# A change to a kernel

A Trainium2 kernel in Tile for eight cores. Each change is traced through the code before it is run; then its result is given, and at the end why.

## The inputs

From the reference program:

~~~python
kernel_name = 'mk_adj_resnorm_d4_adj_r2_62e921'
~~~

The reference program's inputs, by name, type and shape, before any split over the cores:

~~~text
x: bfloat16 [64, 128, 128]
adj: bfloat16 [64, 128, 128]
L0_gnn_Wq: bfloat16 [128, 128]
L0_gnn_Wk: bfloat16 [128, 128]
L0_gnn_Wv: bfloat16 [128, 128]
L1_gnn_W_l: bfloat16 [128, 128]
L1_gnn_W_r: bfloat16 [128, 128]
L1_gnn_w_attn: bfloat16 [16]
L2_gnn_W1: bfloat16 [256, 128]
L2_gnn_b1: bfloat16 [128]
L2_gnn_W2: bfloat16 [128, 128]
L2_gnn_b2: bfloat16 [128]
L2_gnn_gamma: bfloat16 [128]
L2_gnn_beta: bfloat16 [128]
L3_gnn_weight: bfloat16 [128, 128]
L3_gnn_bias: bfloat16 [128]
~~~

## The kernel

This version passes the check below.

~~~python
import numpy as np
import concourse.bass as bass
from concourse import mybir
from concourse.kernels.custom_comms.mesh import tile_mesh_allgather_device
FP32 = mybir.dt.float32
BF16 = mybir.dt.bfloat16
FP16 = mybir.dt.float16
AF = mybir.ActivationFunctionType
ALU = mybir.AluOpType
AX = mybir.AxisListType
G = 8
P = 128
NCH = 10
E = NCH * P
PIECES = [(0, 512), (512, 512), (1024, 256)]
BIG = -1.0e30
EPS = 1e-5
SLOPE = 0.2
def input_shard_spec():
    ax = ("core_a", "core_b", "hbm")
    return {"x": (ax, None, None), "adj": (ax, None, None)}
def kernel(tc, ins, outs):
    nc = tc.nc
    out = outs[0]
    nc.scalar.preload_act_table_set("natural_log_exp_and_others")
    with (
        tc.sbuf_pool(name="const", bufs=1) as cp,
        tc.sbuf_pool(name="keep", bufs=1) as kp,
        tc.psum_pool(name="psz", bufs=3) as psz,
        tc.psum_pool(name="psc", bufs=3) as psc,
        tc.psum_pool(name="psm", bufs=2) as psm,
    ):
      x4 = kp.tile([P, G, P], BF16, name="x4")
      with tc.sbuf_pool(name="work", bufs=2) as wp, tc.sbuf_pool(name="big", bufs=1) as bp, tc.sbuf_pool(name="w3", bufs=3) as w3, tc.sbuf_pool(name="w4", bufs=4) as w4:
        X = kp.tile([P, G, P], BF16, name="X")
        A = kp.tile([P, G, P], BF16, name="A")
        adj = ins["adj"].rearrange("g i j -> i g j")
        xin = ins["x"].rearrange("g n h -> n g h")
        nc.sync.dma_start(out=A[:, 0:4, :], in_=adj[:, 0:4, :])
        nc.scalar.dma_start(out=X[:, 0:4, :], in_=xin[:, 0:4, :])
        nc.sync.dma_start(out=A[:, 4:8, :], in_=adj[:, 4:8, :])
        nc.scalar.dma_start(out=X[:, 4:8, :], in_=xin[:, 4:8, :])
        def load(name, shape, src, eng):
            t = cp.tile(shape, BF16, name=name)
            eng.dma_start(out=t[:], in_=src)
            return t
        Wq = load("Wq", [P, P], ins["L0_gnn_Wq"][:, :], nc.sync)
        Wk = load("Wk", [P, P], ins["L0_gnn_Wk"][:, :], nc.sync)
        Wv = load("Wv", [P, P], ins["L0_gnn_Wv"][:, :], nc.sync)
        Wl = load("Wl", [P, P], ins["L1_gnn_W_l"][:, :], nc.gpsimd)
        Wr = load("Wr", [P, P], ins["L1_gnn_W_r"][:, :], nc.gpsimd)
        W1 = load("W1", [P, 2, P], ins["L2_gnn_W1"].rearrange("(a h) k -> h a k", a=2), nc.gpsimd)
        W2 = load("W2", [P, P], ins["L2_gnn_W2"][:, :], nc.gpsimd)
        W3 = load("W3", [P, P], ins["L3_gnn_weight"][:, :], nc.gpsimd)
        cols = cp.tile([P, 8], BF16, name="cols")
        for k, nm in enumerate(["L2_gnn_b1", "L2_gnn_b2", "L2_gnn_gamma", "L2_gnn_beta", "L3_gnn_bias"]):
            nc.gpsimd.dma_start(out=cols[:, k : k + 1], in_=ins[nm][:].unsqueeze(1))
        wa = ins["L1_gnn_w_attn"]
        for h in range(8):
            nc.sync.dma_start(out=cols[16 * h : 16 * h + 16, 5:6], in_=wa[:].unsqueeze(1))
        ones = cp.tile([P, P], BF16, name="ones")
        nc.vector.memset(ones[:], 1.0)
        ident = cp.tile([P, P], BF16, name="ident")
        nc.gpsimd.affine_select(out=ident[:], in_=ones[:], pattern=[[-1, P]], compare_op=ALU.is_equal, fill=0.0, base=0, channel_multiplier=1)
        U = cp.tile([P, P], BF16, name="U")
        nc.gpsimd.affine_select(out=U[:], in_=ones[:], pattern=[[1, P]], compare_op=ALU.is_gt, fill=0.0, base=0, channel_multiplier=-1)
        C = cp.tile([P, P], BF16, name="C")
        nc.vector.tensor_scalar(out=C[:], in0=ident[:], scalar1=-1.0 / P, scalar2=None, op0=ALU.add)
        iota = cp.tile([P, E + 2], FP16, name="iota")
        nc.gpsimd.iota(iota[:], pattern=[[1, E + 2]], base=0, channel_multiplier=0, allow_small_or_imprecise_dtypes=True)
        icol = cp.tile([P, 1], BF16, name="icol")
        nc.gpsimd.iota(icol[:], pattern=[[1, 1]], base=1, channel_multiplier=1, allow_small_or_imprecise_dtypes=True)
        negbig = cp.tile([P, 32], BF16, name="negbig")
        nc.vector.memset(negbig[:], BIG)
        epsc = cp.tile([P, 1], FP32, name="epsc")
        nc.vector.memset(epsc[:], EPS)
        ones16 = cp.tile([P, 1], BF16, name="ones16")
        nc.vector.memset(ones16[:], 1.0)
        def mm(o, l, r, start=True, stop=True, **kw):
            nc.tensor.matmul(o, lhsT=l, rhs=r, start=start, stop=stop, **kw)
        wps = psz.tile([P, 512], FP32, name="z")
        mm(wps[:, 0:128], Wq[:], Wk[:])
        mm(wps[:, 128:256], Wv[:], C[:])
        mm(wps[:, 256:384], Wl[:], ident[:])
        mm(wps[:, 384:512], Wr[:], ident[:])
        Mqk = cp.tile([P, P], BF16, name="Mqk")
        nc.vector.tensor_copy(out=Mqk[:], in_=wps[:, 0:128])
        WvTC = cp.tile([P, P], BF16, name="WvTC")
        nc.vector.tensor_copy(out=WvTC[:], in_=wps[:, 128:256])
        WlrT = cp.tile([P, 2, P], BF16, name="WlrT")
        nc.vector.tensor_copy(out=WlrT[:].rearrange("p a b -> p (a b)"), in_=wps[:, 256:512])
        def center_rows(name, W):
            m = cp.tile([P, 1], FP32, name=name + "m")
            nc.vector.tensor_reduce(out=m[:], in_=W[:], axis=AX.X, op=ALU.add)
            nc.vector.tensor_scalar(out=m[:], in0=m[:], scalar1=1.0 / P, scalar2=None, op0=ALU.mult)
            t = cp.tile([P, P], BF16, name=name)
            nc.vector.tensor_scalar(out=t[:], in0=W[:], scalar1=m[:], scalar2=None, op0=ALU.subtract)
            return t
        W2c = center_rows("W2c", W2)
        W3c = center_rows("W3c", W3)
        colsf = cp.tile([P, 8], FP32, name="colsf")
        nc.vector.tensor_copy(out=colsf[:, 0:6], in_=cols[:, 0:6])
        gC = cp.tile([P, P], BF16, name="gC")
        nc.vector.tensor_scalar(out=gC[:], in0=C[:], scalar1=colsf[:, 2:3], scalar2=None, op0=ALU.mult)
        rps = psz.tile([P, 512], FP32, name="z")
        mm(rps[:, 384:385], C[:], cols[:, 1:2])
        b2c = cp.tile([P, 1], FP32, name="b2c")
        nc.vector.tensor_copy(out=b2c[:], in_=rps[:, 384:385])
        bg = cp.tile([P, 2], BF16, name="bg")
        nc.vector.tensor_copy(out=bg[:, 0:1], in_=cols[:, 3:4])
        nc.vector.tensor_tensor(out=bg[:, 1:2], in0=b2c[:], in1=colsf[:, 2:3], op=ALU.mult)
        mm(rps[0:2, 0:128], bg[:], C[:])
        mm(rps[0:1, 128:256], cols[:, 4:5], C[:])
        rows2 = cp.tile([2, P], BF16, name="rows2")
        nc.vector.tensor_copy(out=rows2[:], in_=rps[0:2, 0:128])
        biasC = cp.tile([1, P], BF16, name="biasC")
        nc.vector.tensor_copy(out=biasC[:], in_=rps[0:1, 128:256])
        b1row = cp.tile([1, 2, P], BF16, name="b1row")
        nc.vector.memset(b1row[:], 0.0)
        nc.gpsimd.dma_start(out=b1row[:, 0, :], in_=ins["L2_gnn_b1"][:].unsqueeze(0))
        wblk = cp.tile([P, 32], BF16, name="wblk")
        blk = cp.tile([P, 32], BF16, name="blk")
        nc.gpsimd.affine_select(out=blk[:], in_=ones[:, 0:32], pattern=[[-16, 32]], compare_op=ALU.is_ge, fill=0.0, base=0, channel_multiplier=1)
        nc.gpsimd.affine_select(out=blk[:], in_=blk[:], pattern=[[16, 32]], compare_op=ALU.is_ge, fill=0.0, base=15, channel_multiplier=-1)
        nc.vector.tensor_scalar(out=wblk[:], in0=blk[:], scalar1=colsf[:, 5:6], scalar2=None, op0=ALU.mult)
        wblk8 = cp.tile([P, 32], BF16, name="wblk8")
        nc.vector.tensor_scalar(out=wblk8[:], in0=wblk[:], scalar1=1.0 - SLOPE, scalar2=None, op0=ALU.mult)
        slps = psm.tile([P, 512], FP32, name="m")
        mm(slps[:, 0:32], Wl[:], wblk[:])
        Wsl = cp.tile([P, 32], BF16, name="Wsl")
        nc.vector.tensor_scalar(out=Wsl[:], in0=slps[:, 0:32], scalar1=SLOPE, scalar2=None, op0=ALU.mult)
        deg = cp.tile([P, G], FP32, name="deg")
        degb = cp.tile([P, G], BF16, name="degb")
        lo = cp.tile([P, G], FP32, name="lo")
        hi = cp.tile([P, G], FP32, name="hi")
        him1 = cp.tile([P, G], FP32, name="him1")
        half = cp.tile([P, G], FP32, name="half")
        nmid = cp.tile([P, G], FP32, name="nmid")
        dn = cp.tile([P, G], FP32, name="dn")
        one_c = cp.tile([P, 1], FP32, name="one_c")
        nc.vector.memset(one_c[:], 1.0)
        R = kp.tile([P, G, P], FP16, name="R")
        x1 = kp.tile([P, G, P], BF16, name="x1")
        x2 = kp.tile([P, G, P], BF16, name="x2")
        x3 = kp.tile([P, G, P], BF16, name="x3")
        AnT = kp.tile([P, G, P], BF16, name="AnT")
        SI, SJ, SIT = [None] * G, [None] * G, [None] * G
        scale = float(P) ** -0.5
        def ztile():
            return psz.tile([P, 4, P], FP32, name="z")
        def flat(ap):
            return ap.rearrange("p a b -> p (a b)")
        def evac(eng, o, i):
            if eng == "act":
                nc.scalar.copy(out=o, in_=i)
            else:
                nc.vector.tensor_copy(out=o, in_=i)
        def rsqrt_act(t, src, n, bias):
            nc.scalar.activation(out=t, in_=src, func=AF.Ln, bias=bias, scale=1.0 / n)
            nc.scalar.activation(out=t, in_=t, func=AF.Exp, scale=-0.5)
        def layernorm_rows(y, dst):
            sq = wp.tile([P, 4, P], BF16, name="sq")
            nc.scalar.activation(out=sq[:], in_=y, func=AF.Square)
            ss = wp.tile([P, 4], FP32, name="ss")
            nc.vector.tensor_reduce(out=ss[:], in_=sq[:], axis=AX.X, op=ALU.add)
            rsqrt_act(ss[:], ss[:], P, epsc[:])
            nc.vector.tensor_tensor(out=dst, in0=y, in1=ss[:].unsqueeze(2).to_broadcast([P, 4, P]), op=ALU.mult)
        def transpose4(src, name):
            ps = psm.tile([P, 4, P], BF16, name="m")
            for k in range(4):
                nc.tensor.transpose(ps[:, k, :], src[:, k, :], ident[:])
            t = wp.tile([P, 4, P], BF16, name=name)
            evac("act", t[:], ps[:])
            return t
        def degrees(q):
            s = slice(4 * q, 4 * q + 4)
            nc.vector.tensor_reduce(out=deg[:, s], in_=A[:, s, :], axis=AX.X, op=ALU.add)
            nc.vector.tensor_copy(out=degb[:, s], in_=deg[:, s])
            lops = psm.tile([P, 512], FP32, name="m")
            mm(lops[:, 0:4], U[:], degb[:, s])
            nc.vector.tensor_copy(out=lo[:, s], in_=lops[:, 0:4])
            nc.vector.tensor_tensor(out=hi[:, s], in0=lo[:, s], in1=deg[:, s], op=ALU.add)
            nc.vector.tensor_scalar(out=him1[:, s], in0=hi[:, s], scalar1=-1.0, scalar2=None, op0=ALU.add)
            if q == 0:
                nc.vector.tensor_scalar(out=half[:, s], in0=deg[:, s], scalar1=0.5, scalar2=None, op0=ALU.mult)
                nc.vector.scalar_tensor_tensor(out=nmid[:, s], in0=lo[:, s], scalar=-1.0, in1=half[:, s], op0=ALU.mult, op1=ALU.subtract)
                nc.vector.tensor_scalar(out=nmid[:, s], in0=nmid[:, s], scalar1=0.5, scalar2=None, op0=ALU.add)
            nc.scalar.activation(out=dn[:, s], in_=deg[:, s], func=AF.Ln, bias=one_c[:], scale=1.0)
            nc.scalar.activation(out=dn[:, s], in_=dn[:, s], func=AF.Exp, scale=-0.5)
        def structure(g):
            t = wp.tile([P, E], FP16, name="sit_t")
            si = kp.tile([P, E], BF16, name=f"SI{g}")
            if g < 4:
                nc.scalar.activation(out=t[:], in_=iota[:, 0:E], func=AF.Abs, bias=nmid[:, g : g + 1])
                nc.vector.tensor_scalar(out=si[:], in0=t[:], scalar1=half[:, g : g + 1], scalar2=None, op0=ALU.is_lt)
            else:
                nc.vector.tensor_scalar(out=t[:], in0=iota[:, 0:E], scalar1=lo[:, g : g + 1], scalar2=him1[:, g : g + 1], op0=ALU.max, op1=ALU.min)
                nc.vector.tensor_tensor(out=si[:], in0=t[:], in1=iota[:, 0:E], op=ALU.is_equal)
            cum = wp.tile([P, P], FP16, name="cum")
            nc.vector.tensor_tensor_scan(out=cum[:], data0=A[:, g, :], data1=A[:, g, :], initial=lo[:, g : g + 1], op0=ALU.add, op1=ALU.bypass)
            nc.vector.tensor_tensor(out=R[:, g, :], in0=cum[:], in1=A[:, g, :], op=ALU.mult)
            yield
            sj = kp.tile([P, E], BF16, name=f"SJ{g}")
            for (o, w) in PIECES:
                ps = flat(ztile()[:])
                mm(ps[:, 0:w], R[:, g, :], si[:, o : o + w])
                nc.vector.tensor_tensor(out=sj[:, o : o + w], in0=ps[:, 0:w], in1=iota[:, o + 1 : o + w + 1], op=ALU.is_equal)
                yield
            SI[g], SJ[g] = si, sj
            sit = kp.tile([P, NCH, P], BF16, name=f"SIT{g}")
            if g in (0, 1):
                for (c0, n) in [(0, 8), (8, 2)]:
                    ps = psm.tile([P, 8, P], BF16, name="m")
                    for c in range(n):
                        nc.tensor.transpose(ps[:, c, :], si[:, (c0 + c) * P : (c0 + c + 1) * P], ident[:])
                    evac("act", sit[:, c0 : c0 + n, :], ps[:, 0:n, :])
            else:
                ie = psm.tile([P, 512], FP32, name="m")
                for c in range(NCH):
                    mm(ie[:, c : c + 1], si[:, c * P : (c + 1) * P], icol[:])
                ies = kp.tile([P, NCH], FP32, name=f"ies{g}")
                nc.scalar.copy(out=ies[:], in_=ie[:, 0:NCH])
                for c in range(NCH):
                    nc.gpsimd.tensor_scalar(out=sit[:, c, :], in0=iota[:, 1 : P + 1], scalar1=ies[:, c : c + 1], scalar2=None, op0=ALU.is_equal)
            SIT[g] = sit
            yield
        def layer0(q):
            g0 = 4 * q
            mbias = wp.tile([P, 4, P], BF16, name="mbias")
            nc.vector.tensor_scalar(out=mbias[:], in0=A[:, g0 : g0 + 4, :], scalar1=0.0, scalar2=BIG, op0=ALU.is_equal, op1=ALU.mult)
            xT = transpose4(X[:, g0 : g0 + 4, :], "xT")
            yield
            tps = ztile()
            mm(flat(tps[:]), Mqk[:], flat(xT[:]))
            TT = wp.tile([P, 4, P], BF16, name="TT")
            evac("act", TT[:], tps[:])
            yield
            lps = ztile()
            for k in range(4):
                mm(lps[:, k, :], TT[:, k, :], xT[:, k, :])
            em = wp.tile([P, 4, P], FP32, name="em")
            nc.vector.scalar_tensor_tensor(out=em[:], in0=lps[:], scalar=scale, in1=mbias[:], op0=ALU.mult, op1=ALU.add)
            mx = wp.tile([P, 4], FP32, name="mx")
            nc.vector.tensor_reduce(out=mx[:], in_=em[:], axis=AX.X, op=ALU.max, negate=True)
            yield
            pe = wp.tile([P, 4, P], BF16, name="pe")
            sm = wp.tile([P, 4], FP32, name="sm")
            for k in range(4):
                nc.scalar.activation(out=pe[:, k, :], in_=em[:, k, :], func=AF.Exp, bias=mx[:, k : k + 1], accum_out=sm[:, k : k + 1])
            nc.vector.reciprocal(out=sm[:], in_=sm[:])
            yield
            pr = wp.tile([P, 4, P], BF16, name="pr")
            for k in range(4):
                nc.vector.scalar_tensor_tensor(out=pr[:, k, :], in0=pe[:, k, :], scalar=sm[:, k : k + 1], in1=A[:, g0 + k, :], op0=ALU.mult, op1=ALU.add)
            yield
            pT = transpose4(pr, "pT")
            yield
            px = ztile()
            for k in range(4):
                mm(px[:, k, :], X[:, g0 + k, :], pT[:, k, :])
            pxT = wp.tile([P, 4, P], BF16, name="pxT")
            evac("act", pxT[:], px[:])
            yield
            y = ztile()
            for k in range(4):
                mm(y[:, k, :], pxT[:, k, :], WvTC[:], True, False)
                mm(y[:, k, :], xT[:, k, :], C[:], False, True)
            layernorm_rows(y[:], x1[:, g0 : g0 + 4, :])
            yield
        def layer1(q):
            g0 = 4 * q
            xT = transpose4(x1[:, g0 : g0 + 4, :], "x1T")
            yield
            Glr = wp.tile([P, 4, 2, P], BF16, name="Glr")
            for k2 in range(2):
                ps = psz.tile([P, 2, 2, P], FP32, name="z")
                for k in range(2):
                    mm(flat(ps[:, k]), xT[:, 2 * k2 + k, :], flat(WlrT[:]))
                evac("act", Glr[:, 2 * k2 : 2 * k2 + 2], ps[:])
                yield
            sl_ps = psm.tile([P, 4, 32], FP32, name="m")
            for k in range(4):
                mm(sl_ps[:, k, :], xT[:, k, :], Wsl[:])
            sl = wp.tile([P, 4, 32], BF16, name="sl")
            evac("act", sl[:], sl_ps[:])
            reset = bp.tile([P, E + 1], BF16, name="reset")
            hies = []
            for k in range(4):
                hie = w4.tile([P, E + 2], BF16, name="hie")
                nc.vector.tensor_scalar(out=hie[:], in0=iota[:], scalar1=hi[:, g0 + k : g0 + k + 1], scalar2=None, op0=ALU.is_equal)
                hies.append(hie)
            yield
            for (o, w) in [(0, 512), (512, 512), (1024, 257)]:
                ps = psm.tile([P, 512], FP32, name="m")
                for k in range(4):
                    mm(ps[32 * k : 32 * k + 32, 0:w], negbig[:], hies[k][:, o : o + w], tile_position=(0, 32 * k))
                evac("act", reset[:, o : o + w], ps[:, 0:w])
                yield
            mrun = bp.tile([P, E], FP32, name="mrun")
            scs = [psc.tile([P, 512], FP32, name="sc") for _ in range(3)]
            pend = None
            def score(args):
                sc, k, o, w, lz = args
                mm(sc[32 * k : 32 * k + 32, 0:w], sl[:, k, :], SJ[g0 + k][:, o : o + w], True, False, tile_position=(0, 32 * k))
                mm(sc[32 * k : 32 * k + 32, 0:w], wblk8[:], lz[:, 0:w], False, True, tile_position=(0, 32 * k))
                if k == 3:
                    init = -1.0e30 if o == 0 else mrun[:, o - 1 : o]
                    nc.vector.tensor_tensor_scan(out=mrun[:, o : o + w], data0=reset[:, o : o + w], data1=sc[:, 0:w], initial=init, op0=ALU.add, op1=ALU.max)
            for (o, w), sc in zip(PIECES, scs):
                for k in range(4):
                    g = g0 + k
                    z = flat(ztile()[:])
                    mm(z[:, 0:w], Glr[:, k, 1, :], SI[g][:, o : o + w], True, False)
                    mm(z[:, 0:w], Glr[:, k, 0, :], SJ[g][:, o : o + w], False, True)
                    lz = w4.tile([P, 512], BF16, name="lz")
                    nc.scalar.activation(out=lz[:, 0:w], in_=z[:, 0:w], func=AF.Relu)
                    if pend:
                        score(pend)
                    pend = (sc, k, o, w, lz)
                    yield
            score(pend)
            yield
            mseg = mrun
            nc.vector.tensor_tensor_scan(out=mseg[:, ::-1], data0=reset[:, E:0:-1], data1=mrun[:, ::-1], initial=-1.0e30, op0=ALU.add, op1=ALU.max)
            yield
            pexp = wp.tile([P, E], BF16, name="pexp")
            for (o, w), sc in zip(PIECES, scs):
                nc.vector.tensor_tensor(out=mrun[:, o : o + w], in0=sc[:, 0:w], in1=mseg[:, o : o + w], op=ALU.subtract)
                nc.scalar.activation(out=pexp[:, o : o + w], in_=mrun[:, o : o + w], func=AF.Exp)
            yield
            V = bp.tile([P, 4, NCH, 136], BF16, name="V")
            for (c0, n) in [(0, 8), (8, 2)]:
                ps = psm.tile([P, 8, P], BF16, name="m")
                for c in range(n):
                    nc.tensor.transpose(ps[:, c, :], pexp[:, (c0 + c) * P : (c0 + c + 1) * P], ident[:])
                nc.vector.tensor_copy(
                    out=V[:, :, c0 : c0 + n, 128:136],
                    in_=ps[:, 0:n, :].rearrange("p c (g h) -> p g c h", g=4)[:, :, :, 0:8],
                )
                yield
            y1 = wp.tile([P, 4, P], FP32, name="y1")
            mean = wp.tile([P, 4], FP32, name="mean")
            ss = wp.tile([P, 4], FP32, name="ss1")
            def scatter(k):
                g = g0 + k
                u = psm.tile([P, 136], FP32, name="m")
                for c in range(NCH):
                    mm(u[:], SIT[g][:, c, :], V[:, k, c, :], c == 0, c == NCH - 1)
                rd = wp.tile([P, 8], FP32, name="rd")
                nc.vector.reciprocal(out=rd[:], in_=u[:, 128:136])
                r = wp.tile([P, P], BF16, name="r")
                nc.vector.tensor_tensor(out=r[:].rearrange("p (h f) -> p h f", h=8), in0=u[:, 0:128].rearrange("p (h f) -> p h f", h=8), in1=rd[:].unsqueeze(2).to_broadcast([P, 8, 16]), op=ALU.mult)
                r2 = wp.tile([P, P], BF16, name="r2")
                nc.vector.scalar_tensor_tensor(out=r2[:], in0=r[:], scalar=SLOPE, in1=r[:], op0=ALU.mult, op1=ALU.max)
                nc.vector.scalar_tensor_tensor(out=y1[:, k, :], in0=r2[:], scalar=1.0, in1=x1[:, g, :], op0=ALU.mult, op1=ALU.add, accum_out=mean[:, k : k + 1])
            for k in range(4):
                g = g0 + k
                for (c0, n) in [(0, 4), (4, 4), (8, 2)]:
                    ps = ztile()
                    for c in range(n):
                        mm(ps[:, c, :], SJ[g][:, (c0 + c) * P : (c0 + c + 1) * P], Glr[:, k, 1, :])
                    nc.vector.tensor_tensor(
                        out=V[:, k, c0 : c0 + n, 0:128].rearrange("p c (h f) -> p c h f", h=8),
                        in0=ps[:, 0:n, :].rearrange("p c (h f) -> p c h f", h=8),
                        in1=V[:, k, c0 : c0 + n, 128:136].unsqueeze(3).to_broadcast([P, n, 8, 16]),
                        op=ALU.mult,
                    )
                    yield
                if k > 0:
                    scatter(k - 1)
                    yield
            scatter(3)
            yield
            nm = wp.tile([P, 4], FP32, name="nm")
            nc.vector.tensor_scalar(out=nm[:], in0=mean[:], scalar1=-1.0 / P, scalar2=None, op0=ALU.mult)
            sq = wp.tile([P, P], BF16, name="sq1")
            for k in range(4):
                nc.scalar.activation(out=sq[:], in_=y1[:, k, :], func=AF.Square, bias=nm[:, k : k + 1], accum_out=ss[:, k : k + 1])
            rsqrt_act(ss[:], ss[:], P, epsc[:])
            for k in range(4):
                nc.vector.tensor_scalar(out=x2[:, g0 + k, :], in0=y1[:, k, :], scalar1=nm[:, k : k + 1], scalar2=ss[:, k : k + 1], op0=ALU.add, op1=ALU.mult)
            yield
        def layer2(q):
            g0 = 4 * q
            xT = transpose4(x2[:, g0 : g0 + 4, :], "x2T")
            yield
            Hij = wp.tile([P, 4, 2, P], BF16, name="Hij")
            for k2 in range(2):
                ps = psz.tile([P, 2, 2, P], FP32, name="z")
                for k in range(2):
                    mm(flat(ps[:, k]), xT[:, 2 * k2 + k, :], flat(W1[:]), True, False)
                    mm(flat(ps[:, k]), ones[0:1, :], flat(b1row[:]), False, True)
                evac("act", Hij[:, 2 * k2 : 2 * k2 + 2], ps[:])
                yield
            aggT = wp.tile([P, 4, P], BF16, name="aggT")
            dr = wp.tile([P, 4, 2], BF16, name="dr")
            nc.vector.tensor_copy(out=dr[:, :, 0:1], in_=deg[:, g0 : g0 + 4].unsqueeze(2))
            hs, sqs, sitrs, ybs = [None] * 4, [None] * 4, [None] * 4, [None] * 4
            def za(k, p):
                g = g0 + k
                o, w = PIECES[p]
                if p == 0:
                    hs[k] = w4.tile([P, E], BF16, name="h")
                z = flat(ztile()[:])
                mm(z[:, 0:w], Hij[:, k, 0, :], SI[g][:, o : o + w], True, False)
                mm(z[:, 0:w], Hij[:, k, 1, :], SJ[g][:, o : o + w], False, True)
                nc.scalar.activation(out=hs[k][:, o : o + w], in_=z[:, 0:w], func=AF.Relu)
            def yt(k, p):
                o, w = PIECES[p]
                if p == 0:
                    sqs[k] = w3.tile([P, E], BF16, name="sqT")
                yT = flat(ztile()[:])
                mm(yT[:, 0:w], W2c[:], hs[k][:, o : o + w])
                nc.scalar.activation(out=sqs[k][:, o : o + w], in_=yT[:, 0:w], func=AF.Square, bias=b2c[:])
            def rstd(k):
                var = psm.tile([P, 512], FP32, name="m")
                for c in range(NCH):
                    mm(var[:, c : c + 1], sqs[k][:, c * P : (c + 1) * P], ones16[:])
                re = wp.tile([P, NCH], FP32, name="re")
                rsqrt_act(re[:], var[:, 0:NCH], P, epsc[:])
                sitrs[k] = w3.tile([P, NCH, P], BF16, name="sitr")
                nc.gpsimd.tensor_tensor(out=sitrs[k][:], in0=SIT[g0 + k][:], in1=re[:].unsqueeze(2).to_broadcast([P, NCH, P]), op=ALU.mult)
            def yb(k, p):
                c0, n = [(0, 4), (4, 4), (8, 2)][p]
                if p == 0:
                    ybs[k] = w3.tile([P, NCH, P], BF16, name="yb")
                ps = ztile()
                for c in range(n):
                    mm(ps[:, c, :], hs[k][:, (c0 + c) * P : (c0 + c + 1) * P], W2c[:])
                evac("act" if q == 0 else "dve", ybs[k][:, c0 : c0 + n, :], ps[:, 0:n, :])
            def agg(k):
                ag = psm.tile([P, P], FP32, name="m")
                for c in range(NCH):
                    mm(ag[:], ybs[k][:, c, :], sitrs[k][:, c, :], c == 0, c == NCH - 1)
                evac("act", aggT[:, k, :], ag[:])
                rs = psm.tile([P, 1], FP32, name="m")
                for c in range(NCH):
                    mm(rs[:], sitrs[k][:, c, :], ones16[:], c == 0, c == NCH - 1)
                nc.vector.tensor_copy(out=dr[:, k, 1:2], in_=rs[:])
            for step in range(7):
                for p in range(3):
                    if step < 4:
                        za(step, p)
                    if 0 <= step - 1 < 4:
                        yt(step - 1, p)
                        yb(step - 1, p)
                    yield
                if 0 <= step - 1 < 4:
                    rstd(step - 1)
                if 0 <= step - 3 < 4:
                    agg(step - 3)
                yield
            drp = psm.tile([2, 4, P], FP32, name="m")
            for k in range(4):
                mm(drp[:, k, :], dr[:, k, :], ident[:])
            drow = wp.tile([2, 4, P], BF16, name="drow")
            evac("act", drow[:], drp[:])
            y = ztile()
            for k in range(4):
                g = g0 + k
                mm(y[:, k, :], ident[:], x2[:, g, :], True, False)
                mm(y[:, k, :], aggT[:, k, :], gC[:], False, False)
                mm(y[:, k, :], drow[:, k, :], rows2[:], False, True)
            layernorm_rows(y[:], x3[:, g0 : g0 + 4, :])
            yield
        def norm_adj(q):
            g0 = 4 * q
            B = wp.tile([P, 4, P], BF16, name="Bn")
            for k in range(4):
                nc.vector.tensor_tensor(out=B[:, k, :], in0=A[:, g0 + k, :], in1=ident[:], op=ALU.add)
                nc.vector.tensor_scalar(out=B[:, k, :], in0=B[:, k, :], scalar1=dn[:, g0 + k : g0 + k + 1], scalar2=None, op0=ALU.mult)
            yield
            ps = psm.tile([P, 4, P], BF16, name="m")
            for k in range(4):
                nc.tensor.transpose(ps[:, k, :], B[:, k, :], ident[:])
            nc.vector.tensor_tensor(out=AnT[:, g0 : g0 + 4, :], in0=ps[:], in1=dn[:, g0 : g0 + 4].unsqueeze(2).to_broadcast([P, 4, P]), op=ALU.mult)
            yield
        def layer3(q):
            g0 = 4 * q
            px = ztile()
            for k in range(4):
                mm(px[:, k, :], x3[:, g0 + k, :], AnT[:, g0 + k, :])
            pxT = wp.tile([P, 4, P], BF16, name="pxT")
            evac("act", pxT[:], px[:])
            yield
            y = ztile()
            for k in range(4):
                mm(y[:, k, :], ident[:], x3[:, g0 + k, :], True, False)
                mm(y[:, k, :], pxT[:, k, :], W3c[:], False, False)
                mm(y[:, k, :], ones[0:1, :], biasC[:], False, True)
            layernorm_rows(y[:], x4[:, g0 : g0 + 4, :])
            yield
        def chain(*gens):
            for gg in gens:
                yield from gg
        def run(*pairs):
            live = [list(p) for p in pairs]
            while live:
                for p in list(live):
                    for _ in range(p[1]):
                        try:
                            next(p[0])
                        except StopIteration:
                            live.remove(p)
                            break
        degrees(0)
        run((layer0(0), 1), (chain(*[structure(g) for g in range(4)]), 2))
        degrees(1)
        run((layer1(0), 2), (chain(layer0(1), *[structure(g) for g in range(4, 8)]), 1))
        run((chain(norm_adj(0), layer2(0), layer3(0)), 1), (layer1(1), 1))
        run((chain(norm_adj(1), layer2(1), layer3(1)), 1))
      with tc.sbuf_pool(name="ex", bufs=1) as ep:
        every = ep.tile([P, 8, G * P], BF16, name="every")
        tile_mesh_allgather_device(tc, every[:], x4[:].rearrange("p g f -> p (g f)"), "R p f -> S p R f", replica_groups=[list(range(8))])
        nc.sync.dma_start(out=out.rearrange("(r g) n f -> n r g f", r=8)[:, 0:4], in_=every[:, 0:4].rearrange("p r (g f) -> p r g f", g=G))
        nc.scalar.dma_start(out=out.rearrange("(r g) n f -> n r g f", r=8)[:, 4:8], in_=every[:, 4:8].rearrange("p r (g f) -> p r g f", g=G))
~~~

## The check

Each version is built for the chip and then run in the instruction-level simulator with its race detector on. The run must end, and the outputs must be finite and agree with the reference within bounds. A version can fail by a data race, a semaphore race, a deadlock, NaN or inf, wrong values, a read of memory that it has not written, or a refusal by the build. The simulator fills memory that was never written with NaN and refuses most reads of bytes that still belong to an earlier tile. Tile gives a tile its slot at its first write; tiles of one tag take their slots in the order in which the code first writes them, while other ready work may be reordered; a deadlock over slots is found when the kernel is built.

## Change 1, to the kernel above

~~~diff
--- before.py
+++ after.py
@@ -1,7 +1,7 @@
 import numpy as np
 import concourse.bass as bass
 from concourse import mybir
-from concourse.kernels.custom_comms.mesh import tile_mesh_allgather_device
+from concourse.libnrt import PhysicalAddress, get_dma_mask_from_physical, logical_to_physical_core_id
 FP32 = mybir.dt.float32
 BF16 = mybir.dt.bfloat16
 FP16 = mybir.dt.float16
@@ -503,14 +503,34 @@
                         except StopIteration:
                             live.remove(p)
                             break
+        bufs = [nc.dram_tensor(f"gather{q}", [8, 4, P, P], BF16) for q in range(2)]
+        def send(cc, q):
+            total = 0
+            for lg in range(8):
+                ps, pd = [logical_to_physical_core_id(c, 0, trn_type="TRN2") for c in (lg, 0)]
+                total += bin(get_dma_mask_from_physical(ps, pd)).count("1")
+            for arm in tc.SwitchCoreId([mybir.EngineType.Pool, mybir.EngineType.SP], n=256):
+                r = arm.logical % 8
+                dst = logical_to_physical_core_id(arm.logical - r, arm.node_id_4 & 1, trn_type="TRN2")
+                pa = PhysicalAddress.from_phys(dst)
+                cc.remote_dma(
+                    bufs[q][r].rearrange("g n f -> n g f"),
+                    x4[:, 4 * q : 4 * q + 4, :],
+                    remote_sem=cc.sems[q],
+                    pid=pa.pnc,
+                    routing_id=pa.rid,
+                    dma_engine_mask=get_dma_mask_from_physical(arm.pa.phys, dst),
+                )
+                if r == 0:
+                    cc.wait_inc(cc.sems[q], total, acquire=[bufs[q][:]])
+                    o = out.rearrange("(r q g) n f -> q r (g n f)", r=8, q=2)[q]
+                    nc.sync.dma_start(out=o, in_=bufs[q].rearrange("r g n f -> r (g n f)"))
         degrees(0)
         run((layer0(0), 1), (chain(*[structure(g) for g in range(4)]), 2))
         degrees(1)
         run((layer1(0), 2), (chain(layer0(1), *[structure(g) for g in range(4, 8)]), 1))
-        run((chain(norm_adj(0), layer2(0), layer3(0)), 1), (layer1(1), 1))
-        run((chain(norm_adj(1), layer2(1), layer3(1)), 1))
-      with tc.sbuf_pool(name="ex", bufs=1) as ep:
-        every = ep.tile([P, 8, G * P], BF16, name="every")
-        tile_mesh_allgather_device(tc, every[:], x4[:].rearrange("p g f -> p (g f)"), "R p f -> S p R f", replica_groups=[list(range(8))])
-        nc.sync.dma_start(out=out.rearrange("(r g) n f -> n r g f", r=8)[:, 0:4], in_=every[:, 0:4].rearrange("p r (g f) -> p r g f", g=G))
-        nc.scalar.dma_start(out=out.rearrange("(r g) n f -> n r g f", r=8)[:, 4:8], in_=every[:, 4:8].rearrange("p r (g f) -> p r g f", g=G))
+        with tc.collective(replica_groups=[list(range(8))], shared_outs=[b[:] for b in bufs], sems=2) as cc:
+            run((chain(norm_adj(0), layer2(0), layer3(0)), 1), (layer1(1), 1))
+            send(cc, 0)
+            run((chain(norm_adj(1), layer2(1), layer3(1)), 1))
+            send(cc, 1)
~~~

### Trace

1. Hunks in order.
   - Import: `tile_mesh_allgather_device` goes; `PhysicalAddress`, `get_dma_mask_from_physical` and `logical_to_physical_core_id` come in.
   - `bufs`: two DRAM tensors `gather0` and `gather1`, each [8, 4, 128, 128] BF16.
   - `send(cc, q)`: computes `total`, switches on core id over Pool and SP, issues one remote DMA of half of `x4`, and on r == 0 waits and stores to `out`.
   - Schedule: the last two `run` calls sit inside `tc.collective(... sems=2)`, with `send(cc, 0)` between them and `send(cc, 1)` after.
   - Removed: pool `ex`, tile `every`, the all-gather, and the two stores of `out` made on every core.

2. Names and space. The removed import had one use, and it is removed too. `bufs` is made before `send` reads it. `every` took 8 × 1024 × 2 = 16384 bytes per partition after the work pools closed; nothing is added in SBUF or PSUM. No pool tag changes, so slot order in `z`, `sc`, `m` and the work tags is unaltered. `x4` lives in `keep`, which outlasts both sends.

3. Who writes the bytes that the remote DMA reads? `send(cc, 0)` reads `x4[:, 0:4, :]`. These are written by `layernorm_rows(y[:], x4[:, g0 : g0 + 4, :])` in `layer3(0)`, g0 = 0. That generator is the end of the first chain in the `run` call just above the send, so it is traced earlier, and Tile records a VectorE-to-DMA dependency. `send(cc, 1)` reads `x4[:, 4:8, :]`, written by `layer3(1)` with g0 = 4 in the next `run`. Does the second half's write meet the first half's read? Columns 0:4 and 4:8 are disjoint, so there are no shared bytes. Closed by the slices.

4. Shapes and indices of the remote write. Source: [128, 4, 128], order n, g, f. Destination: `bufs[q][r]` is [4, 128, 128], viewed `g n f -> n g f`, hence [128, 4, 128]. Partition is n on both sides and the innermost run is 128 BF16, 256 bytes. The partition step is only in dim 0 of the SBUF side, as the Trainium skill's DMA page requires. Sender r = 0 fills row 0, r = 3 row 3, r = 7 row 7. All eight rows are disjoint, and together they cover the buffer, so the store reads no unwritten row.

5. Store to `out`. The old code put core r, graph g at row r·8 + g. The new view `(r q g) n f -> q r (g n f)` with r=8, q=2 leaves g = 4, so the row is r·8 + q·4 + g. For r = 0, q = 0 these are rows 0..3; for r = 3, q = 1 they are 28..31; for r = 7, q = 1 they are 60..63. The source is `r g n f -> r (g n f)`, shape [8, 65536], and the destination slice has the same shape. `q` holds graphs 4q..4q+3 of each core, matching the slice sent. The dtype is BF16 on both sides: the old SP store copied BF16 `every` to the same `out`, which fixes that no cast is involved. 65536 elements have ample divisors for descriptors, so the 65,535 descriptor limit is not near.

6. Count of the wait. `total` sums the popcount of the mask from core lg to core 0 for lg = 0..7, self included. Each arm sends with `dma_engine_mask=get_dma_mask_from_physical(arm.pa.phys, dst)`, again self included. The Trainium skill's DMA page says that each participating engine posts a strongly ordered +1 after its data, and that only the full count means everything landed. If the remote semaphore takes one increment per engine in the mask, the full sum equals `total`. The wait is then met only when all eight senders' engines finish; an early value cannot pass, since each sender sends once per semaphore.
   Question: `total` uses node index 0 while `dst` uses `arm.node_id_4 & 1`. Both ends of a send shift together, so the mask sizes should correspond; on node 0 they are identical.

7. Can increments from the two sends mix? The first uses `cc.sems[0]`, the second `cc.sems[1]`, each waited on once. A fast core that reaches its second send raises only sems[1] and writes only `gather1`. No wait can be met by the wrong increments.

8. Does core 0 read `gather` before arrival? `cc.wait_inc(..., acquire=[bufs[q][:]])` names the whole buffer as acquired, and the SP DMA reading `bufs[q]` follows it in the arm. The dependency on that buffer orders the store behind the wait, and SP is among the engines of the switch. Remote arrivals before entry are the concern of `shared_outs=[b[:] for b in bufs]`, which declares both buffers to the collective. Each buffer is written once and never reused, so no later write races the store.

9. Deadlock. On core 0 the first switch can hold Pool and SP until the other seven cores send. Those seven wait only for their own `x4` and the collective's entry; their arms have no `wait_inc`. Core 0 issues its own remote DMA before its wait, so its own share is on the way. `layer2(1)` on core 0 has a GPSIMD `tensor_tensor` that may queue behind the wait, which costs time but forms no cycle: no other core needs anything from core 0's second half before sending. The second wait likewise needs only the second halves, core 0's own among them.

10. Neighbours on Pool and SP. The GPSIMD work nearby is `sitr` in `rstd`, with SBUF operands only. There are no crossbar transposes in this kernel (`nc.tensor.transpose` is TensorE), so the hang between transposing DMAs and remote writes in the Trainium skill's hang page has no partner here.

11. What went with the removed block? The stores of `out` on cores 1..7. Now only arms with r == 0 write `out`, so those cores' own `out` stays unwritten. Is each core's copy compared, or only core 0's? The printed code has `input_shard_spec` and no output spec, and the deciding lines are left out. `dst` at `arm.logical - r` shows a gather to the first core, complete there in all 64 rows.

12. Weighing. Rows, slices, counts and order close on the printed lines. The riskiest new access is core 0's SP read of `bufs[q]`, closed by `cc.wait_inc(cc.sems[q], total, acquire=[bufs[q][:]])`. The chief remaining risk is NaN in the unwritten `out` of cores 1..7 should those be compared, then an unseen rule of the collective inside the switch. The forecast is a pass, with that reserve.

Verdict before the run: it passes the check (chance of passing: 64 in 100).

### Result

The version passed the check.

## Why change 1 passed

A near version produced NaN or inf:

~~~text
concourse.bass_interp.WorkerFailure: Worker process crashed during simulation: 3 (exit code 1), 6 (exit code 1)
Worker 3 raised bass_rust.NonfiniteError: gather0 has 524288 nan elements, 100%
(The other workers' errors are in this exception's `raised`, and on stderr.)
~~~

From that version to this one:

~~~diff
--- before.py
+++ after.py
@@ -510,5 +510,5 @@
                 ps, pd = [logical_to_physical_core_id(c, 0, trn_type="TRN2") for c in (lg, 0)]
                 total += bin(get_dma_mask_from_physical(ps, pd)).count("1")
-            for arm in tc.SwitchCoreId([mybir.EngineType.Pool], n=256):
+            for arm in tc.SwitchCoreId([mybir.EngineType.Pool, mybir.EngineType.SP], n=256):
                 r = arm.logical % 8
                 dst = logical_to_physical_core_id(arm.logical - r, arm.node_id_4 & 1, trn_type="TRN2")
@@ -524,6 +524,6 @@
                 if r == 0:
                     cc.wait_inc(cc.sems[q], total, acquire=[bufs[q][:]])
-            dst = out.rearrange("(r q g) n f -> q r (g n f)", r=8, q=2)[q]
-            nc.sync.dma_start(out=dst, in_=bufs[q].rearrange("r g n f -> r (g n f)"))
+                    o = out.rearrange("(r q g) n f -> q r (g n f)", r=8, q=2)[q]
+                    nc.sync.dma_start(out=o, in_=bufs[q].rearrange("r g n f -> r (g n f)"))
         degrees(0)
         run((layer0(0), 1), (chain(*[structure(g) for g in range(4)]), 2))
~~~

The easiest place to break is the store to `out`. The remote DMAs land only in the rows of `bufs[q]` that belong to the gather core, so on the other seven cores `gather0` and `gather1` are never filled.

The near version had `nc.sync.dma_start(out=dst, in_=bufs[q]...)` after the arms, so every core ran it. Its message names worker 3 with `gather0 has 524288 nan elements, 100%`: 8 · 4 · 128 · 128 = 524288, the whole buffer on a core that receives nothing. Worker 6 also crashed, likely the same way.

Here the store stands under `if r == 0:`, and `SP` joins the engines of `tc.SwitchCoreId` so that the SP store can sit in the arm. Only the core that receives reads the buffer.

There the order comes from `cc.wait_inc(cc.sems[q], total, acquire=[bufs[q][:]])`. The call holds no engine; it announces that `cc.sems[q]` will gain `total`, and the later read of the acquired buffer waits for that count. `total` sums the mask bits of all eight senders, the core itself included, and each `q` has its own semaphore and buffer. The rule on never-written memory comes from the check and the message; the wait rule comes from the tools' source.

On a chip. No chip run of this version is shown, and a pass in the simulator leaves that open.

The trace in hindsight. The forecast was right. Steps 6 and 8 decided it for the receiving core, and step 11 noticed that only r == 0 arms store.

Step 9 is false about Pool in "the first switch can hold Pool and SP until the other seven cores send", and again in "queue behind the wait": `wait_inc` executes nothing by default, and core 0's dependent store from `bufs[q]` waits. That store is issued from SP, so SP can be held there, but Pool is not. Its finding of no deadlock stands.

Step 4's "the store reads no unwritten row" is true only on the receiving core; the step did not say that `if r == 0` is what makes it so.

Step 11 rested on left-out lines. The pass settles its doubt: an unwritten `out` on cores 1 to 7 does not fail this check. Step 6 left the increments per engine conditional; the pass agrees with its count.

To carry over. When an all-gather becomes a gather to one core, check that every read of the landing buffer is inside the branch of the core that receives, and that this branch announces the count for that buffer.
